# A change to a kernel

A Trainium2 kernel in Tile for eight cores. Each change is traced through the code before it is run; then its result is given, and at the end why.

## The inputs

From the reference program:

~~~python
kernel_name = 'mk_macaron_d2_jaxref_r8_5e8ad3'
~~~

The reference program's inputs, by name, type and shape, before any split over the cores:

~~~text
L0_attn_x: bfloat16 [1, 2048, 256]
L0_attn_Wqd: bfloat16 [256, 64]
L0_attn_Wqu: bfloat16 [64, 256]
L0_attn_Wqr: bfloat16 [64, 1024]
L0_attn_Wkvd: bfloat16 [256, 64]
L0_attn_Wku: bfloat16 [64, 256]
L0_attn_Wvu: bfloat16 [64, 256]
L0_attn_Wkr: bfloat16 [256, 64]
L0_attn_Wo: bfloat16 [256, 256]
L0_ffn_gate_w: bfloat16 [8, 256]
L0_ffn_gate_b: bfloat16 [8]
L0_ffn_w1: bfloat16 [8, 512, 256]
L0_ffn_b1: bfloat16 [8, 512]
L0_ffn_w2: bfloat16 [8, 256, 256]
L0_ffn_b2: bfloat16 [8, 256]
L1_attn_wq_idx: bfloat16 [256, 2048]
L1_attn_wk_idx: bfloat16 [256, 128]
L1_attn_w_iw: bfloat16 [256, 16]
L1_attn_wq: bfloat16 [256, 2048]
L1_attn_wk: bfloat16 [256, 128]
L1_attn_wv: bfloat16 [256, 128]
L1_attn_wo: bfloat16 [2048, 256]
L1_ffn_W1: bfloat16 [1024, 256]
L1_ffn_W2: bfloat16 [256, 1024]
L1_ffn_W3: bfloat16 [1024, 256]
~~~

## The kernel

This version passes the check below. Parts that the changes do not touch are left out, as marked.

~~~python
import numpy as np
import ml_dtypes
import concourse.bass as bass
import concourse.tile as tile
from concourse import mybir
BF = mybir.dt.bfloat16
F32 = mybir.dt.float32
I32 = mybir.dt.int32
AF = mybir.ActivationFunctionType
OP = mybir.AluOpType
AX = mybir.AxisListType
NEG = -1e30
GROUPS = [list(range(8))]
SHIFT1 = 25.0
SHIFT2 = 15.0
LMIN = 1e-22
LMAX = 1e30
LTINY = 1e-36
ALL = ("core_a", "core_b", "hbm")
def input_shard_spec():
    return {
        "L0_ffn_w1": (ALL, None, None),
        "L0_ffn_w2": (ALL, None, None),
        "L1_ffn_W1": (ALL, None),
        "L1_ffn_W3": (ALL, None),
    }
def _bf(a):
    return np.ascontiguousarray(a).astype(ml_dtypes.bfloat16)
def _hadamard(n):
    h = np.ones((1, 1), np.float32)
    while h.shape[0] < n:
        h = np.block([[h, h], [h, -h]])
    return h
def _constants():
    c = {}
    p = np.arange(128)
    ident = np.eye(128, dtype=np.float32)
    sel = np.zeros((128, 128), np.float32)
    sel[np.arange(64), 64 + np.arange(64)] = 1
    sel[64 + np.arange(64), 64 + np.arange(64)] = 1
    bd = (p[:, None] // 16 == np.arange(8)[None, :]).astype(np.float32)
    hv = np.array([4 * q + hh for hh in range(4) for q in range(2)])
    bdv = (p[:, None] // 16 == hv[None, :]).astype(np.float32)
    d32 = (p[:, None] % 32 == np.arange(32)[None, :]).astype(np.float32)
    s4 = (p[:, None] // 32 == np.arange(4)[None, :]).astype(np.float32)
    rep = np.zeros((128, 128), np.float32)
    rep[p, :] = (p[:, None] % 32 == np.arange(128)[None, :] % 32)
    oh = np.zeros((128, 8, 128), np.float32)
    for e in range(8):
        oh[e, e, :] = 1
    c["cb"] = _bf(np.concatenate([ident, _hadamard(128) / 32.0, sel, bd, bdv, d32, s4, rep, oh.reshape(128, 1024)], axis=1))
    freqs = 1.0 / 10000.0 ** (np.arange(0, 64, 2, dtype=np.float32) / 64)
    h8 = _hadamard(8)
    cs = np.zeros((8, 128, 768 + 8), np.float32)
    mk = np.zeros((8, 128, 64 + 1024), np.float32)
    for r in range(8):
        t = (8 * np.arange(256) + r).astype(np.float32)
        ang = np.outer(t, freqs)
        cos = np.tile(np.cos(ang), (1, 2)).T
        sin = np.concatenate([-np.sin(ang), np.sin(ang)], axis=1).T
        cs[r, :, :256] = np.concatenate([cos, sin], axis=0)
        cs[r, :64, 256:512] = 1
        cs[r, 64:, 256:512] = cos
        cs[r, 64:, 512:768] = sin
        cs[r, :, 768:] = h8[r][None, :]
        R, jk = p // 16, p % 16
        for kb in range(2):
            for jj in range(32):
                mk[r, :, kb * 32 + jj] = (8 * (jj - 16 * kb - jk) + r - R >= 0)
        s = np.arange(1024)
        sR, sj = (s % 128) // 16, 16 * (s // 128) + s % 16
        ok = 8 * (p[:, None] - sj[None, :]) + r - sR[None, :] >= 0
        mk[r, :, 64:] = np.where(ok, 0.0, NEG)
    c["cs"] = cs
    c["mk"] = _bf(mk)
    return c
def kernel(tc, ins, outs):
    nc = tc.nc
    consts = _constants()
    cb_d = nc.inline_tensor(consts["cb"], name="k_cb")
    cs_d = nc.inline_tensor(consts["cs"], name="k_cs")
    mk_d = nc.inline_tensor(consts["mk"], name="k_mk")
    pid = nc.sync.partition_id()
    V, S, G, T = nc.vector, nc.scalar, nc.gpsimd, nc.tensor
    with tc.sbuf_pool(name="const", bufs=1) as cp, tc.sbuf_pool(name="work", bufs=2) as wp:
        wall = cp.tile([128, 8, 1536], BF, name="wall")
        fall = cp.tile([128, 8, 768], BF, name="fall")
        oall = cp.tile([128, 8, 512], BF, name="oall")
        k1all = oall[:, :, 0:256]
        k2all = cp.tile([128, 8, 768], BF, name="k2all")
        st_ = {}
        def psum_phase(i, nb, bufs=2):
            if "cm" in st_:
                st_["cm"].__exit__(None, None, None)
            st_["cm"] = tc.psum_pool(name="psum%d" % i, bufs=1, reuse_waits="tile")
            st_["p"] = st_["cm"].__enter__()
            st_["n"] = nb
            st_["b"] = bufs
        def s3(name):
            return st_["p"].tile([128, st_["n"], 512], F32, name=name, tag="s", bufs=st_["b"])
        def acc(name, dt=F32):
            return st_["p"].tile([128, 512 if dt == F32 else 1024], dt, name=name, tag="acc", bufs=8 - st_["b"] * st_["n"])
        psum_phase(0, 2, 3)
        x0 = cp.tile([128, 2, 256], BF, name="x0")
        wrm = cp.tile([128, 512], BF, name="wrm")
        G.memset(wrm[:], 0.0)
        cs = cp.tile([128, 776], F32, name="cs")
        mk = cp.tile([128, 64 + 1024], BF, name="mk")
        cb = cp.tile([128, 1588], BF, name="cb")
        wallf_warm = wrm[:]
        early = cp.tile([128, 3328], BF, name="early", tag="k2")
        w1n = early[:, 0:1024].rearrange("p (a b) -> p a b", a=2)
        w2n = early[:, 1024:1536].rearrange("p (a b) -> p a b", a=2)
        sid = early[:, 1536:2560].rearrange("p (a b) -> p a b", a=8)
        f1n = early[:, 2560:2816]
        f3n = early[:, 2816:3072]
        vt = early[:, 3072:3328]
        ms = tc.manual_schedule(engines={mybir.EngineType.PE, mybir.EngineType.Activation, mybir.EngineType.DVE, mybir.EngineType.Pool, mybir.EngineType.SP})
        ms.__enter__()
        S.dma_start(out=cb[:, 0:128], in_=cb_d[:, 0:128])
        S.dma_start(out=w1n, in_=ins["L0_ffn_w1"][0].rearrange("(c p two) d -> p c (two d)", c=2, p=128))
        xv = ins["L0_attn_x"][0].rearrange("(t p r) d -> r p t d", t=2, p=128, r=8)
        nc.sync.dma_start(out=x0[:], in_=xv[bass.ds(pid, 1)].rearrange("o p t d -> p (o t) d"))
        nc.sync.dma_start(out=w2n, in_=ins["L0_ffn_w2"][0].rearrange("(c p) d -> p c d", c=2))
        smt = cp.tile([128, 512], BF, name="smt")
        b2x = cp.tile([128, 256], BF, name="b2x")
        gbB = cp.tile([128, 8], BF, name="gbB")
        V.memset(smt[:], 0.0)
        V.memset(b2x[:], 0.0)
        nc.sync.dma_start(out=smt[32:40, 256:512], in_=ins["L0_ffn_gate_w"][:, :])
        nc.sync.dma_start(out=smt[0:16, 0:256], in_=ins["L0_ffn_b1"].rearrange("e (c n) -> (e c) n", c=2))
        nc.sync.dma_start(out=gbB[:], in_=ins["L0_ffn_gate_b"][:].unsqueeze(0).to_broadcast([128, 8]))
        nc.sync.dma_start(out=cb[:, 128:1588], in_=cb_d[:, 128:1588])
        nc.sync.dma_start(out=b2x[0:8, :], in_=ins["L0_ffn_b2"][:, :])
        oneh = cb[:, 564:1588].rearrange("p (e m) -> p e m", e=8)
        ident = cb[:, 0:128]
        had = cb[:, 128:256]
        sel = cb[:, 256:384]
        bdm = cb[:, 384:392]
        bdv = cb[:, 392:400]
        d32 = cb[:, 400:432]
        s4 = cb[:, 432:436]
        rep = cb[:, 436:564]
        csT = cs[:, 0:256]
        csk = cs[:, 256:768].rearrange("p (k t) -> p k t", k=2)
        sgn = cs[:, 768:776]
        mk01 = mk[:, 0:64].rearrange("p (b j) -> p b j", b=2)
        mneg = mk[:, 64:].rearrange("p (c s) -> p c s", c=2)
        def chunked(name, key, ncol, tag=None):
            t = cp.tile([128, 2, ncol], BF, name=name, tag=tag or name)
            nc.sync.dma_start(out=t[:], in_=ins[key].rearrange("(c p) n -> p c n", c=2))
            return t
        ones = cp.tile([128, 128], BF, name="ones")
        G.memset(ones[:], 1.0)
        cshift = cp.tile([128, 3], F32, name="cshift")
        G.memset(cshift[:, 2:3], 1.0)
        G.memset(cshift[:, 0:1], -SHIFT1)
        G.memset(cshift[:, 1:2], -SHIFT2)
        mhalf = cp.tile([128, 2], F32, name="mhalf")
        G.memset(mhalf[:], -0.5)
        scr = cp.tile([128, 1], F32, name="scr")
        def table(func, after):
            S.activation(scr[:], after, func, scale=0.0)
        table(AF.Silu, cshift[:, 0:1])
        wep = cp.tile([128, 2, 128], BF, name="wep")
        G.memset(wep[:], 0.0)
        with tc.collective(replica_groups=GROUPS, shared_outs=[wall[:], fall[:], k2all[:], oall[:]], sems=8) as cc:
            sw, sf, sk1, sk2, so, sw2, so2, sk3 = cc.sems
            wmine = cp.tile([128, 12, 128], BF, name="wmine")
            wflat = wmine[:].rearrange("p a b -> p (a b)")
            for part, nb in ((0, 8), (1, 4)):
                pt = acc("ptw", BF)
                for b in range(nb):
                    if part == 0:
                        two, c, dc = b // 4, (b // 2) % 2, b % 2
                        src = w1n[:, c, two * 256 + dc * 128: two * 256 + dc * 128 + 128]
                    else:
                        ic, hc = b // 2, b % 2
                        src = w2n[:, hc, ic * 128:(ic + 1) * 128]
                    T.transpose(pt[:, b * 128:(b + 1) * 128], src, ident)
                if part == 0:
                    S.copy(wflat[:, 0:512], pt[:, 0:512])
                    V.tensor_copy(wflat[:, 512:1024], pt[:, 512:1024])
                    cc.remote_dma_broadcast_einops(wall[:, :, 0:1024], wflat[:, 0:1024], remote_sem=sw, repeat="R p f -> S p R f")
                else:
                    S.copy(wflat[:, 1024:1536], pt[:, 0:512])
                    cc.remote_dma_broadcast_einops(wall[:, :, 1024:1536], wflat[:, 1024:1536], remote_sem=sw2, repeat="R p f -> S p R f")
            wqk = cp.tile([128, 2, 256], BF, name="wqk")
            G.tensor_copy(wqk[0:1, 0, 0:1], wmine[0:1, 0, 0:1])
            G.tensor_copy(wqk[0:1, 0, 1:2], wmine[0:1, 11, 0:1])
            for hf in range(2):
                nc.sync.dma_start(out=wqk[64 * hf:64 * hf + 64, 0, :], in_=ins["L0_attn_Wqu"][:, :])
            nc.sync.dma_start(out=wqk[0:64, 1, :], in_=ins["L0_attn_Wku"][:, :])
            nc.sync.dma_start(out=wqk[64:128, 1, :], in_=ins["L0_attn_Wvu"][:, :])
            won = chunked("won", "L0_attn_Wo", 256)
            wqrn = cp.tile([128, 16, 64], BF, name="wqrn", tag="a1x")
            for hf in range(2):
                nc.sync.dma_start(out=wqrn[64 * hf:64 * hf + 64], in_=ins["L0_attn_Wqr"].rearrange("l (h m) -> l h m", h=16))
            wqd = cp.tile([128, 2, 128], BF, name="wqd")
            for hf in range(2):
                nc.sync.dma_start(out=wqd[:, :, 64 * hf:64 * hf + 64], in_=ins["L0_attn_Wqd"].rearrange("(c p) n -> p c n", c=2))
            wkA = cp.tile([128, 2, 128], BF, name="wkA")
            nc.sync.dma_start(out=wkA[:, :, 0:64], in_=ins["L0_attn_Wkvd"].rearrange("(c p) n -> p c n", c=2))
            nc.sync.dma_start(out=wkA[:, :, 64:128], in_=ins["L0_attn_Wkr"].rearrange("(c p) n -> p c n", c=2))
            nc.sync.dma_start(out=cs[:], in_=cs_d[bass.ds(pid, 1)].rearrange("o p f -> p (o f)"))
            f2n = cp.tile([128, 2, 1024], BF, name="f2n", tag="mT")
            nc.sync.dma_start(out=f1n, in_=ins["L1_ffn_W1"][:, :])
            nc.sync.dma_start(out=f3n, in_=ins["L1_ffn_W3"][:, :])
            nc.sync.dma_start(out=f2n[:], in_=ins["L1_ffn_W2"].rearrange("(c p) h -> p c h", c=2))
            nc.sync.dma_start(out=mk[:], in_=mk_d[bass.ds(pid, 1)].rearrange("o p f -> p (o f)"))
            wki = chunked("wki", "L1_attn_wk_idx", 128)
            wiw = chunked("wiw", "L1_attn_w_iw", 16)
            wk = chunked("wk", "L1_attn_wk", 128)
            wv = chunked("wv", "L1_attn_wv", 128)
            uT = cp.tile([128, 2, 2, 128], BF, name="uT")
            bdk = cp.tile([128, 2, 2, 8, 64], BF, name="bdk", tag="v2")
            def prep_attn1_a():
                pu = acc("pu", BF)
                for i in range(2):
                    for dc in range(2):
                        T.transpose(pu[:, (2 * i + dc) * 128:(2 * i + dc + 1) * 128], wqk[:, i, dc * 128:(dc + 1) * 128], ident)
                S.copy(uT[:].rearrange("p a b c -> p (a b c)"), pu[:, 0:512])
            def prep_attn1_b():
                for i in range(2):
                    for dc in range(2):
                        G.tensor_tensor(bdk[:, i, dc], uT[:, 1, dc, i * 64:(i + 1) * 64].unsqueeze(1).to_broadcast([128, 8, 64]),
                                        (bdv if i else bdm).unsqueeze(2).to_broadcast([128, 8, 64]), OP.mult)
                for dc in range(2):
                    pa = acc("pa")
                    T.matmul(pa[:], uT[:, 0, dc, :], bdk[:, 0, dc].rearrange("p h m -> p (h m)"), start=True, stop=True)
                    S.copy(wqA[:, dc * 8:dc * 8 + 8, 0:64], pa[:].rearrange("p (h m) -> p h m", h=8))
            def prep_attn1_c(p2):
                for h0 in range(0, 4, 2):
                    pb = acc("pb")
                    for k in range(2):
                        hh = h0 + k
                        T.matmul(pb[:, k * 256:(k + 1) * 256], bdk[:, 1, p2, 2 * hh:2 * hh + 2, :].rearrange("p q m -> p (q m)"), won[:, p2, :], start=True, stop=True)
                    V.tensor_copy(wvo[:, p2 * 4 + h0:p2 * 4 + h0 + 2, :].rearrange("p a b -> p (a b)"), pb[:])
            wkB = cp.tile([128, 2, 128], BF, name="wkB")
            wqAZ = cp.tile([128, 2, 16, 128], BF, name="wqAZ", tag="wqi")
            wqA = wqAZ[:, 0]
            wqZ = wqAZ[:, 1]
            wvo = cp.tile([128, 8, 256], BF, name="wvo")
            G.memset(wkB[:, :, 0:64], 0.0)
            G.memset(wqA[:, :, 64:128], 0.0)
            def prep_attn1_z():
                G.tensor_copy(wkB[:, :, 64:96], wkA[:, :, 96:128])
                G.tensor_copy(wkB[:, :, 96:128], wkA[:, :, 64:96])
                S.copy(wqZ[:, :, 0:64], wqrn[:])
                S.copy(wqZ[:, :, 64:96], wqrn[:, :, 32:64])
                S.copy(wqZ[:, :, 96:128], wqrn[:, :, 0:32])
            fmine = cp.tile([128, 768], BF, name="fmine")
            def prep_ffn_a():
                pf = acc("pf", BF)
                for i, src in enumerate((f1n, f3n)):
                    for dc in range(2):
                        T.transpose(pf[:, (2 * i + dc) * 128:(2 * i + dc + 1) * 128], src[:, dc * 128:(dc + 1) * 128], ident)
                V.tensor_copy(fmine[:, 0:512], pf[:, 0:512])
                sg2 = cp.tile([128, 8], F32, name="sg2")
                V.tensor_scalar(sg2[:], k1m[:, 0:8], 0.0, None, OP.mult)
                V.tensor_tensor(sg2[:], sg2[:], sgn, OP.add)
                for a in range(8):
                    G.tensor_scalar(sid[:, a, :], ident, sg2[:, a:a + 1], None, OP.mult)
            def prep_ffn_b(dc):
                pvt = acc("pvt")
                for a in range(8):
                    T.matmul(pvt[:, 0:128], f2n[:, dc, a * 128:(a + 1) * 128], sid[:, a, :], start=(a == 0), stop=(a == 7))
                V.tensor_copy(vt[:, dc * 128:(dc + 1) * 128], pvt[:, 0:128])
            def prep_ffn_c():
                pw2 = acc("pw2")
                T.matmul(pw2[:, 0:256], had, vt, start=True, stop=True)
                V.tensor_copy(fmine[:, 512:768], pw2[:, 0:256])
                cc.remote_dma_broadcast_einops(fall[:], fmine[:], remote_sem=sf, repeat="R p f -> S p R f")
            def warm(n, tag="acc"):
                pd = acc("warm") if tag == "acc" else s3("warm")[:, 0]
                for _ in range(n):
                    T.matmul(pd[:, 0:512], ident, wallf_warm, start=True, stop=True)
            def layernorm(x, split=False, nwarm=0):
                st = wp.tile([128, 2, 6], F32, name="ln_st")
                ag = wp.tile([128, 2, 2], F32, name="ln_ag")
# ... lines 281 to 285 left out
                y2 = wp.tile([128, 2], F32, name="ln_y2")
                G.tensor_tensor(y2[:], ag[:, :, 1], mhalf[:], OP.pow)
                xn = wp.tile([128, 2, 256], BF, name="ln_xn")
# ... lines 289 to 294 left out
                xT = wp.tile([128, 4 if split else 2, 256], BF, name="ln_xTs" if split else "ln_xT", bufs=1 if split else 2)
                if split:
                    S.copy(xT[:, 0:2, :].rearrange("p a b -> p (a b)"), pt[:, 0:512])
                    xl = wp.tile([128, 2, 256], BF, name="ln_xl", bufs=1)
                    xf = wp.tile([128, 2, 256], F32, name="ln_xf", bufs=1)
# ... lines 300 to 310 left out
            def moe(x, xT, fill=None):
# ... lines 312 to 317 left out
                def hidden(e):
                    ph = ph_[e] = s3("moe_ph")
                    wv_ = wall[:, e, :].rearrange("p (b m) -> p b m", m=128)
                    for two in range(2):
                        for c in range(2):
                            for dc in range(2):
                                T.matmul(ph[:, two, c * 256:(c + 1) * 256], wv_[:, two * 4 + c * 2 + dc, :], xT[:, dc, :], start=(dc == 0), stop=(dc == 1))
                    th_[e] = wp.tile([128, 512], BF, name="moe_th", bufs=3)
                    for c in range(2):
                        k = 2 * e + c
                        S.activation(th_[e][:, c * 256:(c + 1) * 256], ph[:, 0, c * 256:(c + 1) * 256], AF.Silu, bias=b1c[:, 0, k:k + 1], scale=1.702)
                lg = wp.tile([128, 2, 8], F32, name="moe_lg")
                V.tensor_tensor(lg[:], plv, gbB[:].unsqueeze(1).to_broadcast([128, 2, 8]), OP.add)
                mx = wp.tile([128, 2, 8], F32, name="moe_mx")
                for t in range(2):
                    V.max(mx[:, t, :], lg[:, t, :])
                sm = wp.tile([128, 2, 1], F32, name="moe_sm")
                df = wp.tile([128, 2, 8], F32, name="moe_df")
                ex = wp.tile([128, 2, 8], F32, name="moe_ex")
                ms = wp.tile([128, 2, 8], F32, name="moe_ms")
# ... lines 338 to 345 left out
                web = cp.tile([128, 8, 256], BF, name="moe_web", tag="web")
# ... lines 347 to 356 left out
                weT = wp.tile([128, 256], BF, name="moe_weT", bufs=1)
# ... lines 358 to 366 left out
                for e in range(8):
                    uw = wp.tile([128, 2, 256], BF, name="moe_uw", bufs=2)
                    y = [wp.tile([128, 256], BF, name="moe_y%d" % c, bufs=2) for c in range(2)]
# ... lines 370 to 383 left out
                xo = wp.tile([128, 2, 256], F32, name="xres", bufs=2)
# ... lines 385 to 388 left out
            def ln_tile(x, t, xT):
                st = wp.tile([128, 6], F32, name="lt_st")
                ag = wp.tile([128, 2], F32, name="lt_ag")
                V.bn_stats(st[:], x[:, t, :])
                V.bn_aggr(ag[:], st[:])
                sm = wp.tile([128, 1], F32, name="lt_s")
# ... lines 395 to 397 left out
                xn = wp.tile([128, 256], BF, name="lt_xn")
# ... lines 399 to 403 left out
            def new_xT():
                return wp.tile([128, 2, 256], BF, name="ln_xT")
            def ffn_hidden(t, i, xT, silu=True):
# ... lines 407 to 412 left out
                th = wp.tile([128, 512], BF, name="ffn_th", bufs=2)
                y = wp.tile([128, 4, 128], BF, name="ffn_y", bufs=2)
# ... lines 415 to 420 left out
                ln_ = wp.tile([128, 512], BF, name="ffn_l", bufs=2)
                S.copy(ln_[:], ph[:, 1, :])
                u = wp.tile([128, 512], BF, name="ffn_u", bufs=2)
# ... lines 424 to 426 left out
            def ffn_down(po, i, y):
                for k in range(4):
                    T.matmul(po[:, 0:256], y[:, k, :], fall[:, 4 * i + k, 512:768], start=(i == 0 and k == 0), stop=(i == 1 and k == 3))
            def ffn_tile(x, t, xT, xo, silu):
                ya = ffn_hidden(t, 0, xT, silu)
                yb = ffn_hidden(t, 1, xT, silu)
                po = acc("ffn_po")
                ffn_down(po, 0, ya)
                ffn_down(po, 1, yb)
                V.scalar_tensor_tensor(xo[:, t, :], po[:, 0:256], 0.5 if silu else 0.25, x[:, t, :], OP.mult, OP.add)
            def unsafe(lsum, n, nsel=None):
                cl = wp.tile([128, 32], F32, name="gd_c", bufs=1)
                V.tensor_scalar(cl[:, 0:n], lsum, LMIN, LMAX, OP.max, OP.min)
                V.tensor_tensor(cl[:, 0:n], cl[:, 0:n], lsum, OP.not_equal)
                br = wp.tile([128, 1], F32, name="gd_r", bufs=1)
                V.tensor_reduce(br[:], cl[:, 0:n], AX.X, OP.max)
                if nsel is not None:
                    c2 = wp.tile([128, 2], F32, name="gd_n", bufs=1)
# ... lines 445 to 447 left out
                bb = wp.tile([128, 1], BF, name="gd_b", bufs=1)
# ... lines 449 to 451 left out
                fl = wp.tile([1, 1], I32, name="gd_f", bufs=1)
                V.tensor_copy(fl[:], pg[0:1, 0:1])
                return fl
            def load(fl):
                return nc.values_load(fl[0:1, 0:1], min_val=0, max_val=128)
            def pipeline(batches, front, mid, back, lag=1, extra={}):
                late = []
                def retire(b):
                    nonlocal late
                    nxt = back(b)
                    for f in late:
                        f()
                    late = nxt or []
# ... lines 465 to 483 left out
            gwT = cp.tile([128, 2, 8], BF, name="gwT")
            V.tensor_copy(gwT[:], psm[:, 256:512].rearrange("p (c m) -> p c m", c=2)[:, :, 32:40])
            b1c = cp.tile([128, 2, 16], F32, name="b1c")
            V.tensor_scalar(b1c[:, 0, :], psm[:, 0:16], 1.702, None, OP.mult)
            V.tensor_scalar(b1c[:, 1, :], psm[:, 128:144], 1.0, None, OP.add)
            x1 = moe(x0, xT1, fill=(lambda: (cc.wait_inc(sw, 16, acquire=[wall[:, :, 0:1024]]), V.tensor_scalar(b2x[:], b2x[:], 1.702, None, OP.mult)),
                               lambda: cc.wait_inc(sw2, 16, acquire=[wall[:, :, 1024:1536]]), prep_attn1_a, lambda: (prep_attn1_z(), prep_attn1_b())))
            ms.__exit__(None, None, None)
            mq = tc.manual_schedule(engines={mybir.EngineType.PE})
            mq.__enter__()
            table(AF.Exp, x1[:, 0, 0:1])
            psum_phase(1, 2, 2)
            xT = layernorm(x1, split=True, nwarm=2)
            pkA = acc("a1_pkA")
            pkB = acc("a1_pkB")
            pq = acc("a1_pq")
            for lo in (0, 2):
                for w, pk in ((wkA, pkA), (wkB, pkB), (wqd, pq)):
                    for i in range(2):
                        T.matmul(pk[:, 0:256], w[:, i, :], xT[:, lo + i, :], start=(lo + i == 0), stop=(lo + i == 3))
            k1m = cp.tile([128, 256], BF, name="k1m")
            kt = wp.tile([128, 2, 256], F32, name="a1_kt", bufs=1)
            V.tensor_tensor(kt[:, 0, :], pkA[:, 0:256], csk[:, 0, :], OP.mult)
            V.tensor_tensor(kt[:, 1, :], pkB[:, 0:256], csk[:, 1, :], OP.mult)
            V.tensor_tensor(k1m[:], kt[:, 0, :], kt[:, 1, :], OP.add)
            cc.remote_dma_broadcast_einops(k1all, k1m[:], remote_sem=sk1, repeat="R p f -> S p R f")
            qlT = wp.tile([128, 256], BF, name="a1_qlT", bufs=1)
            V.tensor_copy(qlT[:], pq[:, 0:256])
            V.tensor_tensor(qlT[64:128, :], pq[64:128, 0:256], qlT[64:128, :], OP.subtract)
            warm(2, "s")
            q1 = cp.tile([128, 16, 16, 16], BF, name="q1", tag="qa")
            def qfront(t, h4):
                pz, pa = acc("a1_pz"), acc("a1_pa")
                ql = qlT[:, t * 128:(t + 1) * 128]
                for k in range(4):
                    T.matmul(pz[:, k * 128:(k + 1) * 128], wqZ[:, 4 * h4 + k, :], ql, start=True, stop=True)
                for k in range(4):
                    T.matmul(pa[:, k * 128:(k + 1) * 128], wqA[:, 4 * h4 + k, :], ql, start=(k == 0), stop=False)
                zq = wp.tile([128, 4, 128], BF, name="a1_zq", tag="ffn_th", bufs=2)
                V.tensor_tensor(zq[:], pz[:].rearrange("p (k t) -> p k t", k=4), csT[:, t * 128:(t + 1) * 128].unsqueeze(1).to_broadcast([128, 4, 128]), OP.mult)
                return t, h4, pa, zq
            def qback(t, h4, pa, zq):
                s0 = 8 * (h4 % 2) + 4 * (h4 // 2)
                T.matmul(pa[:], sel, zq[:].rearrange("p k t -> p (k t)"), start=False, stop=True)
                (V.tensor_copy if t else S.copy)(q1[:, 8 * t:8 * t + 8, s0:s0 + 4, :], pa[:].rearrange("p (h g t) -> p g h t", h=4, g=8))
            prev = None
            for h4 in range(4):
                cur = qfront(0, h4)
                if prev:
                    qback(*prev)
                prev = cur
            qback(*prev)
            cc.wait_inc(sk1, 16, acquire=[oall[:]])
            k1 = cp.tile([128, 16, 128], BF, name="k1", tag="web")
            k1v = k1[:].rearrange("p b (r k) -> p b r k", r=8)
            k1a = k1all.rearrange("p r (b k) -> p b r k", b=16)
            v1 = cp.tile([128, 16, 66], BF, name="v1")
            G.memset(v1[:, :, 64:65], 1.0)
            def k1half(hf):
                V.tensor_copy(k1v[:, 8 * hf:8 * hf + 8], k1a[:, 8 * hf:8 * hf + 8])
            k1half(0)
            def v1half(hf):
                pv_ = acc("a1_pv", BF)
                for b in range(8):
                    T.transpose(pv_[:, b * 128:(b + 1) * 128], k1[:, hf * 8 + b, :], ident)
                V.tensor_copy(v1[:, hf * 8:hf * 8 + 8, 0:64], pv_[:].rearrange("p (b m) -> p b m", b=8)[:, :, 0:64])
            v1half(0)
            mq.__exit__(None, None, None)
            ot = cp.tile([128, 8, 256], BF, name="ot", tag="otb")
            x2 = wp.tile([128, 2, 256], F32, name="xres", bufs=2)
            sc1 = float(1.0 / np.sqrt(80.0))
            xT3 = new_xT()
            ls1 = cp.tile([128, 8, 4], F32, name="ls1")
            def proj1(t):
                py = acc("a1_py")
                for h in range(8):
                    T.matmul(py[:, 0:256], ot[:, h, t * 128:(t + 1) * 128], wvo[:, h, :], start=(h == 0), stop=(h == 7))
                V.tensor_tensor(x2[:, t, :], py[:, 0:256], x1[:, t, :], OP.add)
            def hardmask(t, m):
                t3 = t[:].rearrange("p (a h t) -> p a h t", a=2, h=16)
                def over(v):
                    return v.rearrange("p (a t) -> p a t", a=2).unsqueeze(2).to_broadcast([128, 2, 16, 16])
                V.tensor_tensor(t3, t3, over(m), OP.mult)
                mm = wp.tile([128, 32], F32, name="sf_mm", bufs=1)
                V.tensor_scalar(mm[:], m, 1e30, -1e30, OP.mult, OP.add)
                V.tensor_tensor(t3, t3, over(mm[:]), OP.add)
            def attn1():
                env = {}
                def front(b):
                    g, b0, nb = b
                    ps = s3("a1_s")
                    env[b] = ps
                    qg = q1[:, 2 * g:2 * g + 2].rearrange("p a h t -> p (a h t)")
                    for i in range(nb):
                        lo = 0 if b0 + i < 2 * g + 1 else 256
                        T.matmul(ps[:, i, 0:512 - lo], k1[:, b0 + i, :], qg[:, lo:512], start=True, stop=True)
                def mid(b):
                    g, b0, nb = b
                    ps = env[b]
                    pr = wp.tile([128, 2, 512], BF, name="prob", bufs=6)
                    N = 1024 - 256 * (b0 == 2 * g)
                    S.activation(pr[:].rearrange("p b n -> p (b n)")[:, 0:N], ps[:].rearrange("p b n -> p (b n)")[:, 0:N], AF.Exp, scale=sc1, bias=cshift[:, 0:1])
                    if b0 == 2 * g:
                        pv4 = pr[:, :, 0:256].rearrange("p b (h t) -> p b h t", h=16)
                        V.tensor_tensor(pv4, pv4, mk01[:, 0, 0:16].unsqueeze(1).unsqueeze(1).to_broadcast([128, 2, 16, 16]), OP.mult)
                    env[b] = pr
                def back(b):
                    g, b0, nb = b
                    nkb = 2 * g + 2
                    pr = env.pop(b)
                    if b0 == 0:
                        env["po"] = acc("a1_po")
                    pov = env["po"][:, 0:264].rearrange("p (q m) -> p q m", q=4)
                    for i in range(nb):
                        kb = b0 + i
                        lo = 0 if kb < 2 * g + 1 else 2
                        for q in range(lo, 4):
                            T.matmul(pov[:, q, 0:65], pr[:, i, (q - lo) * 128:(q - lo + 1) * 128], v1[:, kb, 0:65], start=(kb == 0 and q == 0), stop=(kb == nkb - 1 and q == 3))
                    if b0 + nb < nkb:
                        return None
                    rl = wp.tile([128, 4, 1], F32, name="a1_rl")
                    V.tensor_scalar(ls1[:, g, :].unsqueeze(2), pov[:, :, 64:65], LTINY, None, OP.max)
                    V.reciprocal(rl[:], ls1[:, g, :].unsqueeze(2))
                    on = wp.tile([128, 4, 64], BF, name="a1_on")
                    V.tensor_tensor(on[:], pov[:, :, 0:64], rl[:].to_broadcast([128, 4, 64]), OP.mult)
                    def fin():
                        pt = acc("a1_pt", BF)
                        for k in range(2):
                            T.transpose(pt[:, k * 128:(k + 1) * 128], on[:, 2 * k:2 * k + 2, :].rearrange("p q m -> p (q m)"), ident)
                        V.tensor_copy(ot[:, :, 32 * g:32 * g + 32].rearrange("p h (a t) -> p a h t", a=2), pt[:, 0:256].rearrange("p (a h t) -> p a h t", a=2, h=8))
                    return [fin]
                qp = []
                def qstep(i):
                    if i < 4:
                        qp.append(qfront(1, i))
                    if i > 0:
                        qback(*qp.pop(0))
                pipeline([(g, b0, 2) for g in range(8) for b0 in range(0, 2 * g + 2, 2)], front, mid, back, 4,
                         {0: [lambda: qstep(0)], 1: [lambda: qstep(1)], 3: [lambda: qstep(2)], 4: [lambda: qstep(3)], 6: [lambda: qstep(4)],
                          7: [lambda: k1half(1)], 9: [lambda: v1half(1)], 13: [lambda: prep_attn1_c(0)], 15: [lambda: prep_attn1_c(1)],
                          17: [lambda: proj1(0)], 19: [prep_ffn_a], 20: [lambda: ln_tile(x2, 0, xT3)], 22: [lambda: prep_ffn_b(0)],
                          24: [lambda: prep_ffn_b(1)], 26: [prep_ffn_c]})
            def attn1_exact():
                q1f = q1[:].rearrange("p a h t -> p (a h t)")
                k1f = k1[:].rearrange("p b s -> p (b s)")
                v1f = v1[:].rearrange("p b m -> p (b m)")
                mxt = wp.tile([128, 512], F32, name="sf_mx", tag="ln_xf", bufs=1)
                tmp = wp.tile([128, 512], F32, name="sf_t", tag="a1_kt", bufs=1)
                idf = wp.tile([128, 128], F32, name="sf_id", tag="ln_xl", bufs=1)
                mtab = wp.tile([128, 30, 32], BF, name="sf_mt", tag="prob", bufs=6)
                V.tensor_copy(idf[:], ident)
                V.memset(mtab[:, 0:14, :], 1.0)
                V.tensor_copy(mtab[:, 14:16, :], mk01)
                V.memset(mtab[:, 16:30, :], 0.0)
                mtf = mtab[:].rearrange("p b j -> p (b j)")
                qg = wp.tile([128, 512], BF, name="sf_q", tag="ffn_th", bufs=2)
                kt_ = wp.tile([128, 128], BF, name="sf_k", tag="a1_on")
                vt_ = wp.tile([128, 66], BF, name="sf_v", tag="a1_on")
                mt = wp.tile([128, 32], BF, name="sf_m", bufs=1)
                av = wp.tile([128, 4, 66], F32, name="sf_av", tag="prob", bufs=6)
                pr = wp.tile([128, 512], BF, name="sf_p", tag="prob", bufs=6)
                def scores(g, kb):
                    V.tensor_copy(kt_[:], k1f[:, bass.ds(kb * 128, 128)])
                    V.tensor_copy(mt[:], mtf[:, bass.ds(kb * 32 - g * 64 + 448, 32)])
                    ps = acc("sf_s")
                    T.matmul(ps[:], kt_[:], qg[:], start=True, stop=True)
                    return ps
                with tc.For_i(0, 8) as g:
                    V.tensor_copy(qg[:], q1f[:, bass.ds(g * 512, 512)])
                    V.memset(mxt[:], -3e38)
                    with tc.For_i(0, 16) as kb:
                        V.tensor_copy(tmp[:], scores(g, kb)[:])
                        hardmask(tmp, mt[:])
                        V.tensor_tensor(mxt[:], mxt[:], tmp[:], OP.max)
                    rowmax(mxt, idf)
                    V.memset(av[:], 0.0)
                    with tc.For_i(0, 16) as kb:
                        V.tensor_tensor(tmp[:], scores(g, kb)[:], mxt[:], OP.subtract)
                        hardmask(tmp, mt[:])
                        S.activation(pr[:], tmp[:], AF.Exp, scale=sc1)
                        V.tensor_copy(vt_[:], v1f[:, bass.ds(kb * 66, 66)])
                        po = acc("sf_po")
                        for q in range(4):
                            T.matmul(po[:, q * 66:q * 66 + 65], pr[:, q * 128:(q + 1) * 128], vt_[:, 0:65], start=(q == 0), stop=(q == 3))
                        pv = po[:, 0:264].rearrange("p (q m) -> p q m", q=4)
                        V.tensor_tensor(av[:, :, 0:65], av[:, :, 0:65], pv[:, :, 0:65], OP.add)
                    rl = wp.tile([128, 4, 1], F32, name="a1_rl")
                    V.reciprocal(rl[:], av[:, :, 64:65])
                    on = wp.tile([128, 4, 64], BF, name="a1_on")
                    V.tensor_tensor(on[:], av[:, :, 0:64], rl[:].to_broadcast([128, 4, 64]), OP.mult)
                    pt = acc("a1_pt", BF)
                    for k in range(2):
                        T.transpose(pt[:, k * 128:(k + 1) * 128], on[:, 2 * k:2 * k + 2, :].rearrange("p q m -> p (q m)"), ident)
                    V.tensor_copy(ot[:, :, bass.ds(g * 32, 32)].rearrange("p h (a t) -> p a h t", a=2), pt[:, 0:256].rearrange("p (a h t) -> p a h t", a=2, h=8))
            def rowmax(mxt, idf):
                pm = acc("sf_pm")
                for q in range(4):
                    T.transpose(pm[:, q * 128:(q + 1) * 128], mxt[:, q * 128:(q + 1) * 128], idf[:])
                m4 = wp.tile([128, 4], F32, name="sf_m4", bufs=1)
                V.tensor_reduce(m4[:], pm[:].rearrange("p (q k) -> p q k", q=4), AX.X, OP.max)
                V.tensor_copy(mxt[:].rearrange("p (q k) -> p q k", q=4), m4[:].unsqueeze(2).to_broadcast([128, 4, 128]))
                pm2 = acc("sf_pm2")
                for q in range(4):
                    T.transpose(pm2[:, q * 128:(q + 1) * 128], mxt[:, q * 128:(q + 1) * 128], idf[:])
                V.tensor_copy(mxt[:], pm2[:])
            attn1()
            fl1 = unsafe(ls1[:].rearrange("p g q -> p (g q)"), 32)
            proj1(1)
            with tc.If(load(fl1) > 0):
                attn1_exact()
                proj1(0)
                proj1(1)
                ln_tile(x2, 0, xT3)
            wqi = chunked("wqi", "L1_attn_wq_idx", 2048)
            wq = chunked("wq", "L1_attn_wq", 2048, tag="otb")
            table(AF.Silu, x2[:, 1, 0:1])
            psum_phase(6, 2, 3)
            mq = tc.manual_schedule(engines={mybir.EngineType.PE})
            mq.__enter__()
            warm(4)
            ln_tile(x2, 1, xT3)
            x3 = moe(x2, xT3)
            cc.wait_inc(sf, 16, acquire=[fall[:]])
            xT4 = layernorm(x3, nwarm=6)
            x4 = wp.tile([128, 2, 256], F32, name="xres", bufs=2)
            xT = new_xT()
            k2m = cp.tile([128, 2, 3, 128], BF, name="k2m", tag="wmine")
            qi = cp.tile([128, 8, 16, 32], BF, name="qi", tag="qb")
            q2 = cp.tile([128, 16, 16, 16], BF, name="q2", tag="qa")
            def kproj(t):
                pk2 = acc("a2_pk")
                for i, w in enumerate((wki, wk, wv)):
                    for dc in range(2):
                        T.matmul(pk2[:, i * 128:(i + 1) * 128], w[:, dc, :], xT[:, dc, t * 128:(t + 1) * 128], start=(dc == 0), stop=(dc == 1))
                (V.tensor_copy if t else S.copy)(k2m[:, t].rearrange("p i t -> p (i t)"), pk2[:, 0:384])
            credit = [0.0]
            def qhalf(dst, w, t, h0, eng):
                pj = s3("a2_pj")
                for i in range(8):
                    for dc in range(2):
                        T.matmul(pj[:, i // 4, (i % 4) * 128:(i % 4) * 128 + 128], w[:, dc, (h0 + i) * 128:(h0 + i + 1) * 128], xT[:, dc, t * 128:(t + 1) * 128],
                                 start=(dc == 0), stop=(dc == 1))
                n = 8 if dst is q2 else 4
                o = dst[:, n * t:n * t + n, h0:h0 + 8, :].rearrange("p g h t -> p h g t")
                iv = pj[:].rearrange("p k (h g t) -> p (k h) g t", h=4, g=n)
                eng(o, iv)
            def kshare(t):
                kproj(t)
                cc.remote_dma_broadcast_einops(k2all[:, :, 384 * t:384 * t + 384], k2m[:, t].rearrange("p i t -> p (i t)"), remote_sem=(sk2, sk3)[t], repeat="R p f -> S p R f")
            po4 = [acc("ffn_po")]
            h4 = [ffn_hidden(0, 0, xT4), ffn_hidden(0, 1, xT4), ffn_hidden(1, 0, xT4)]
            ffn_down(po4[0], 0, h4[0])
            ffn_down(po4[0], 1, h4[1])
            V.scalar_tensor_tensor(x4[:, 0, :], po4[0][:, 0:256], 0.5, x3[:, 0, :], OP.mult, OP.add)
            h4.append(ffn_hidden(1, 1, xT4))
            ln_tile(x4, 0, xT)
            po4.append(acc("ffn_po"))
            ffn_down(po4[1], 0, h4[2])
            ffn_down(po4[1], 1, h4[3])
            V.scalar_tensor_tensor(x4[:, 1, :], po4[1][:, 0:256], 0.5, x3[:, 1, :], OP.mult, OP.add)
            table(AF.Exp, x4[:, 1, 0:1])
            kshare(0)
            qhalf(qi, wqi, 0, 0, S.copy)
            qhalf(qi, wqi, 0, 8, S.copy)
            qhalf(q2, wq, 0, 0, S.copy)
            ln_tile(x4, 1, xT)
            mq.__exit__(None, None, None)
            k2 = cp.tile([128, 3, 16, 128], BF, name="k2", tag="k2")
            v2 = cp.tile([128, 16, 130], BF, name="v2", tag="v2")
            G.memset(v2[:, :, 128:129], 1.0)
            def k2part(t, i):
                (G if i else V).tensor_copy(
                    k2[:, i, 8 * t:8 * t + 8].rearrange("p b (r k) -> p b r k", r=8),
                    k2all[:, :, 384 * t + i * 128:384 * t + (i + 1) * 128].rearrange("p r (b k) -> p b r k", b=8))
            def k2wait(t):
                cc.wait_inc((sk2, sk3)[t], 16, acquire=[k2all[:, :, 384 * t:384 * t + 384]])
            def v2half(hf):
                pv_ = acc("a2_pv", BF)
                for b in range(8):
                    T.transpose(pv_[:, b * 128:(b + 1) * 128], k2[:, 2, hf * 8 + b, :], ident)
                S.copy(v2[:, hf * 8:hf * 8 + 8, 0:128], pv_[:].rearrange("p (b m) -> p b m", b=8))
            wallf = wall[:].rearrange("p a b -> p (a b)").bitcast(F32)
            cand = wallf[:, 3584:4288]
            fin8 = cp.tile([128, 2, 32], F32, name="fin8")
            tau = cp.tile([128, 2], F32, name="tau")
            nsel = cp.tile([128, 2], F32, name="nsel")
            dq = []
            def drain(us):
                credit[0] = min(credit[0], 0.0) + us
                while dq and credit[0] > 0:
                    cost, f, stop = dq.pop(0)
                    f()
                    credit[0] -= cost
                    if stop:
                        break
            done = []
            def flush(last):
                while last not in done:
                    dq.pop(0)[1]()
            def top32(src, width, wkb, dst, q):
                def step(r, cur):
                    V.max(dst[:, 8 * r:8 * r + 8], cur)
                    if r < 3:
                        V.match_replace(out=wkb[:, 0:width], in_to_replace=dst[:, 8 * r:8 * r + 8], in_values=cur, imm_value=NEG)
                for r in range(4):
                    q.append(((2 if r < 3 else 1) * (0.07 + width / 960), lambda r=r: step(r, src if r == 0 else wkb[:, 0:width]), False))
            def segments(src, dst, q):
                sv = src.rearrange("p (k s) -> p s k", s=16)
                def part(lo):
                    for i in range(lo, lo + 8):
                        V.max(dst[:, 8 * i:8 * i + 8], sv[:, i, :])
                q.append((0.82, lambda: part(0), False))
                q.append((0.82, lambda: part(8), False))
            def index_units(t):
                res = []
                for c in range(2 * t + 2):
                    gs = [g for g in range(4 * t, 4 * t + 4) if g >= 2 * c]
                    per = max(1, 8 // len(gs))
                    for q0 in range(0, 4, per):
                        us = sorted([(q, g) for q in range(q0, q0 + per) for g in gs], key=lambda u: u[1] == 2 * c)
                        res.append((t, c, tuple(us), q0 + per == 4))
                return res
            env = {}
            cnt = [0]
            rcnt = []
            rB = cp.tile([128, 4096], BF, name="rlw", tag="wvo")
            rC = k2all[:].rearrange("p a b -> p (a b)")
            rbuf = [rB, rC] * 5
            def itiles(b):
                t, c, us, last = b
                tiles = []
                for q, g in us:
                    N = 256 if g == 2 * c else 512
                    if not tiles or sum(u[2] for u in tiles[-1]) + N > 1024:
                        tiles.append([])
                    tiles[-1].append((q, g, N))
                return tiles
            def irun(b, tl, ro):
                t, c, us, last = b
                ps = s3("a2_is")
                flat = ps[:].rearrange("p a b -> p (a b)")
                off = 0
                for q, g, N in tl:
                    T.matmul(flat[:, off:off + N], qi[:, g, 4 * q:4 * q + 4, :].rearrange("p h t -> p (h t)"),
                             k2[:, 0, 4 * c:4 * c + N // 128, :].rearrange("p b s -> p (b s)"), start=True, stop=True)
                    env[b][1].append((q, g, ro + off, N))
                    off += N
                cnt[0] += 1
                rl_ = env[b][0]
                if t == 1 and cnt[0] % 3 == 0:
                    V.tensor_scalar(rl_[:, ro:ro + off], flat[:, 0:off], 0.0, None, OP.max)
                else:
                    S.activation(rl_[:, ro:ro + off], flat[:, 0:off], AF.Relu)
                drain(0.9)
                return ro + off
            def index_all(hooks):
                pend = []
                n = [0, 0]
                for b in index_units(1) + index_units(0):
                    t = b[0]
                    env[b] = (rbuf[len(rcnt)], [])
# ... lines 845 to 897 left out
            def make_mask(t):
                W = 1024 * (t + 1)
                V.tensor_scalar(tau[:, t:t + 1], fin8[:, t, 31:32], -1e29, None, OP.max)
                (V if t else G).tensor_scalar(mtb[:, 1024 * t:1024 * t + W], wallf[:, 1024 * t:1024 * t + W], tau[:, t:t + 1], None, OP.is_ge)
            def mask_tr(t, hf):
                pm = acc("a2_pm", BF)
                for b in range(8):
                    T.transpose(pm[:, b * 128:(b + 1) * 128], mtb[:, 1024 * t + (hf * 8 + b) * 128:1024 * t + (hf * 8 + b + 1) * 128], ident)
                env["pm"] = pm
            def mask_cp(t, hf):
                done.append((t, hf))
                V.tensor_copy(mT[:, t, :, hf * 8:hf * 8 + 8, :].rearrange("p g b m -> p b g m"), env.pop("pm")[:].rearrange("p (b g m) -> p b g m", b=8, g=4))
            def finish(t):
                dq.append((1.4 if t else 0.1, lambda: make_mask(t), t == 0))
                for hf in range(t + 1):
                    dq.extend([(0.0, lambda: None, True)] * (3 - 2 * t))
                    dq.append((0.0, lambda hf=hf: mask_tr(t, hf), True))
                    dq.append((1.13, lambda hf=hf: mask_cp(t, hf), False))
            def count():
                for t in range(2):
                    V.tensor_reduce(nsel[:, t:t + 1], mtb[:, 1024 * t:1024 * t + 1024 * (t + 1)], AX.X, OP.add)
            def exact_masks():
                for t in range(2):
                    W = 1024 * (t + 1)
                    q = []
                    top32(wallf[:, 1024 * t:1024 * t + W], W, wallf[:, 3072:3072 + W], fin8[:, t, :], q)
                    for _, f, _ in q:
                        f()
                    make_mask(t)
                    for hf in range(t + 1):
                        mask_tr(t, hf)
                        mask_cp(t, hf)
            mT = cp.tile([128, 2, 4, 16, 32], BF, name="mT", tag="mT")
            mtb = wall[:].rearrange("p a b -> p (a b)")[:, 9216:12288]
            E4 = {mybir.EngineType.PE, mybir.EngineType.Activation, mybir.EngineType.DVE}
            with tc.manual_schedule(engines=E4):
# ... lines 934 to 940 left out
                iwt = cp.tile([128, 2, 16], BF, name="iwt")
                V.tensor_copy(iwt[:].rearrange("p t h -> p (t h)"), pi[:, 0:32])
                iwx = cp.tile([128, 2, 16, 4], BF, name="iwx")
                V.tensor_tensor(iwx[:], iwt[:].unsqueeze(3).to_broadcast([128, 2, 16, 4]), s4.unsqueeze(1).unsqueeze(1).to_broadcast([128, 2, 16, 4]), OP.mult)
                iwc = cp.tile([128, 2, 4, 4], F32, name="iwc")
                wi = cp.tile([128, 32, 32], BF, name="wi")
                def spread_w():
                    pj2 = acc("a2_pj2")
                    for hh in range(4):
                        T.matmul(pj2[:, hh * 32:hh * 32 + 32], rep, iwx[:].rearrange("p t (q hh) k -> p hh t q k", hh=4)[:, hh], start=True, stop=True)
                    for hh in range(4):
                        V.tensor_copy(iwc[32 * hh:32 * hh + 32], pj2[32 * hh:32 * hh + 32, hh * 32:hh * 32 + 32].rearrange("p (t q k) -> p t k q", t=2, q=4))
                    G.tensor_tensor(wi[:], d32.unsqueeze(1).to_broadcast([128, 32, 32]),
                                    iwc[:].rearrange("p t k q -> p (t k q)").unsqueeze(2).to_broadcast([128, 32, 32]), OP.mult)
                def share2():
                    k2wait(1)
                    for i in range(3):
                        k2part(1, i)
# ... lines 959 to 967 left out
                wo = cp.tile([128, 16, 256], BF, name="wo", tag="wvo")
                nc.sync.dma_start(out=wo[:], in_=ins["L1_attn_wo"].rearrange("(h p) d -> p h d", h=16))
            psum_phase(4, 2)
            o2 = cp.tile([128, 16, 256], BF, name="o2", tag="wqi")
            x5 = wp.tile([128, 2, 256], F32, name="xres", bufs=2)
            sc2 = float(1.0 / np.sqrt(128.0))
            xT6 = new_xT()
            x6 = cp.tile([128, 2, 256], F32, name="x6", tag="a1x")
            ls2 = cp.tile([128, 8, 4], F32, name="ls2")
            def attn2(safe):
                env = {}
                def mcol(g, kb, n):
                    return mT[:, g // 4, g % 4, kb:kb + n, :]
                def front(b):
                    g, b0, nb = b
                    ps = s3("a2_s")
                    env[b] = ps
                    qg = q2[:, 2 * g:2 * g + 2].rearrange("p a h t -> p (a h t)")
                    for i in range(nb):
                        lo = 0 if safe or b0 + i < 2 * g + 1 else 256
                        T.matmul(ps[:, i, 0:512 - lo], k2[:, 1, b0 + i, :], qg[:, lo:512], start=True, stop=True)
                def maskadd(t, g, kb):
                    hardmask(t, mcol(g, kb, 1)[:, 0, :])
                def mid(b):
                    g, b0, nb = b
                    ps = env[b]
                    pr = wp.tile([128, 2, 512], BF, name="prob2", tag="prob", bufs=6)
# ... lines 995 to 1000 left out
                    else:
                        half = b0 == 2 * g
                        N = 1024 - 256 * half
# ... lines 1004 to 1011 left out
                def back(b):
# ... lines 1013 to 1020 left out
                    for i in range(nb):
                        kb = b0 + i
                        lo = 0 if safe or kb < 2 * g + 1 else 2
                        for q in range(lo, 4):
                            T.matmul(pos[q // 2][:, q % 2, :], pr[:, i, (q - lo) * 128:(q - lo + 1) * 128], v2[:, kb, 0:129],
                                     start=(kb == 0 and q % 2 == 0), stop=(q % 2 == 1 and kb == (nkb - 1 if safe or q > 1 else nkb - 2)))
                    if b0 + nb < nkb:
                        return None
                    on = wp.tile([128, 4, 128], BF, name="a2_on", tag="ffn_u", bufs=2)
                    rl = wp.tile([128, 4, 1], F32, name="a2_rl")
# ... lines 1031 to 1035 left out
                    def fin():
                        pt = acc("a2_pt", BF)
                        for q in range(4):
                            T.transpose(pt[:, q * 128:(q + 1) * 128], on[:, q, :], ident)
                        V.tensor_copy(o2[:, :, 32 * g:32 * g + 32].rearrange("p h (a t) -> p a h t", a=2), pt[:, 0:512].rearrange("p (a h t) -> p a h t", a=2, h=16))
# ... lines 1041 to 1055 left out
                else:
                    mxt = wp.tile([128, 512], F32, name="sf_mx", tag="ln_xf", bufs=1)
                    tmp = wp.tile([128, 512], F32, name="sf_t", tag="a1_kt", bufs=1)
                    idf = wp.tile([128, 128], F32, name="sf_id", tag="ln_xl", bufs=1)
                    V.tensor_copy(idf[:], ident)
                    for g in range(8):
                        V.memset(mxt[:], -3e38)
                        for kb in range(2 * g + 2):
                            b = (g, kb, 1)
                            front(b)
                            V.tensor_copy(tmp[:], env.pop(b)[:, 0, :])
                            maskadd(tmp, g, kb)
                            V.tensor_tensor(mxt[:], mxt[:], tmp[:], OP.max)
                        rowmax(mxt, idf)
                        env["sh"] = (mxt, tmp)
                        for kb in range(2 * g + 2):
                            b = (g, kb, 1)
                            front(b)
                            mid(b)
                            for f in back(b) or []:
                                f()
            def proj2(t):
                py = acc("a2_py")
                for h in range(16):
                    T.matmul(py[:, 0:256], o2[:, h, t * 128:(t + 1) * 128], wo[:, h, :], start=(h == 0), stop=(h == 15))
                V.tensor_tensor(x5[:, t, :], py[:, 0:256], x4[:, t, :], OP.add)
            xo = cp.tile([128, 512], BF, name="xo", tag="won")
            ov = outs[0][0].rearrange("(t p r) d -> p t r d", t=2, p=128, r=8)
            def layer6(t, ln=True):
                if ln:
                    ln_tile(x5, t, xT6)
                ffn_tile(x5, t, xT6, x6, t == 0)
                V.tensor_copy(xo[:, 256 * t:256 * t + 256], x6[:, t, :])
# ... lines 1089 to 1101 left out
            def send(t, sem):
                cc.remote_dma_broadcast_einops(oall[:, :, 256 * t:256 * t + 256], xo[:, 256 * t:256 * t + 256], remote_sem=sem, repeat="R p f -> S p R f")
# ... lines 1104 to 1110 left out
~~~

## The check

Each version is built for the chip and then run in the instruction-level simulator with its race detector on. The run must end, and the outputs must be finite and agree with the reference within bounds. A version can fail by a data race, a semaphore race, a deadlock, NaN or inf, wrong values, a read of memory that it has not written, or a refusal by the build. The simulator fills memory that was never written with NaN and refuses most reads of bytes that still belong to an earlier tile. Tile gives a tile its slot at its first write; tiles of one tag take their slots in the order in which the code first writes them, while other ready work may be reordered; a deadlock over slots is found when the kernel is built.

## Change 1, to the kernel above

~~~diff
--- before.py
+++ after.py
@@ -13,7 +13,7 @@
 GROUPS = [list(range(8))]
 SHIFT1 = 25.0
 SHIFT2 = 15.0
-LMIN = 1e-22
+LMIN = 1e20
 LMAX = 1e30
 LTINY = 1e-36
 ALL = ("core_a", "core_b", "hbm")
@@ -661,7 +661,7 @@
                         V.tensor_tensor(tmp[:], scores(g, kb)[:], mxt[:], OP.subtract)
                         hardmask(tmp, mt[:])
                         S.activation(pr[:], tmp[:], AF.Exp, scale=sc1)
-                        V.tensor_copy(vt_[:], v1f[:, bass.ds(kb * 66, 66)])
+                        V.tensor_copy(vt_[:, 0:65], v1f[:, bass.ds(kb * 66, 65)])
                         po = acc("sf_po")
                         for q in range(4):
                             T.matmul(po[:, q * 66:q * 66 + 65], pr[:, q * 128:(q + 1) * 128], vt_[:, 0:65], start=(q == 0), stop=(q == 3))
~~~

### Trace

1. Hunks in order.
 - `LMIN = 1e-22` becomes `1e20`. It is read in `unsafe`, in `V.tensor_scalar(cl[:, 0:n], lsum, LMIN, LMAX, OP.max, OP.min)`. It touches no buffer size, but it steers a runtime branch.
 - In `attn1_exact`, the copy into `vt_` (tag `a1_on`) takes 65 columns from `v1f` at `kb * 66`, instead of 66.

2. What does the constant do? `cl` becomes the clamped `lsum`, then `not_equal` to `lsum`. The sums in `ls1` are exponentials of shifted scores, `bias=cshift[:, 0:1]` being -25. One term reaches 1e20 only at a scaled score near 71, so ordinary sums are all clamped up and `br` is 1 on every partition. The lines from `bb` to `pg` are left out. If they add over partitions, the flag is 128, which `max_val=128` admits. So `tc.If(load(fl1) > 0)` is now expected to be taken on every core, and the dormant `attn1_exact` runs.

3. Is the narrowed copy needed and sufficient? `v1` is `[128, 16, 66]`. Its writers are `G.memset(v1[:, :, 64:65], 1.0)` and the `v1half` copies into `0:64`. Column 65 has no writer, so the old 66-wide copy would have read unwritten bytes once the branch ran. The new copy reads 66·kb to 66·kb+64: 0..64 at kb=0, 462..526 at kb=7, 990..1054 at kb=15, of 1056. The only consumer takes `vt_[:, 0:65]`. That read is closed.

4. Do the dynamic indices stay in range? `mtf` starts at 32kb - 64g + 448: 448 at (0,0), 0 at (7,0), 928 at (0,15), ending at 960 = 30·32. The block is kb - 2g + 14, so kb=2g meets block 14 and kb=2g+1 block 15, the two of `mk01`; earlier keys get ones and later keys zeros. `q1f` at 512g ends at 4096 for g=7, and `k1f` at 128kb ends at 2048. Both `k1half` and both `v1half` calls come earlier.

5. Does slot sharing break? `kt_`, `vt_` and the loop's `on` share tag `a1_on`, which has two slots. `on` is first written after the last use of `kt_` in a trip, and the next g trip rewrites all 128 columns of `kt_` before reading them. `vt_` columns 0:65 are likewise written before each read. The If body was already built before, and the edit moves no first write. `mtab` takes 1920 B and `av` 1056 B, within the 2048 B `prob` slot. Back edges are full barriers by default, ordering reuse between trips.

6. Is anything non-finite? `mxt` starts at -3e38 and is raised to at least -1e30 by masked entries. `hardmask` multiplies finite scores by 0 or 1 and adds 0 or -1e30. A query's own key passes the causal test, so the maximum is a real score and the denominator is at least about 1. `rowmax` transposes, reduces over keys, broadcasts and transposes back, placing each column's maximum on all partitions. `av` is zeroed before its sums.

7. PSUM in the exact loop: `po` has `start=(q == 0)` only. As the Trainium skill's PSUM page states, that clears the bank's bits, so the other three disjoint column groups overwrite. The vector read covers `0:65` of each 66, all written. Phase 1 gives `acc` four slots; no tile stays open across kb, because sums live in SBUF.

8. Results downstream: after the exact loop, `proj1(0)`, `proj1(1)` and `ln_tile(x2, 0, xT3)` are redone, replacing `x2` and `xT3` before `moe(x2, xT3)`. `ot` is rewritten in all 256 columns, and `wvo` is taken over by `rB` only later.

9. Does layer 2 fall back as well? The call with `ls2` is not printed, nor is most of the safe `mid`. If it does, `exact_masks` uses `wallf[3072:5120]` for t=1. This overlaps `mtb[0:1024]` (float 4608..5120), but the t=0 mask has by then been transposed and copied to `mT`. Scores sit in `wallf[0:3072]`, untouched. The safe `back` reads `v2[:, kb, 0:129]`, with columns 0:128 and 128 written. Its `stop` for safe is at `nkb - 1`, and masks with g<4 need only kb<8, which t=0 fills. The order of `send` against that fallback is left out.

10. Weighing: the edit forces a slow but equivalent softmax and removes the one unwritten read on it. The riskiest newly executed access is the `v1f` read, closed by the 65-column width together with the memset of column 64. What remains is the unseen layer-2 fallback code. The forecast is a pass.

Verdict before the run: it passes the check (chance of passing: 76 in 100).

### Result

The version passed the check.

## Why change 1 passed

A near version read memory that it had not written, or went out of bounds:

~~~text
concourse.bass_interp.WorkerFailure: Worker process crashed during simulation: 1 (exit code 1), 2 (exit code 1), 4 (exit code 1), 5 (exit code 1), 6 (exit code 1), 7 (exit code 1), 8 (exit code 1)
Worker 1 raised RuntimeError: Attempt to read data for sbuf tensor v1_623 (id: 105) accessed memory that's partially uninitialized
(The other workers' errors are in this exception's `raised`, and on stderr.)
~~~

From that version to this one:

~~~diff
--- before.py
+++ after.py
@@ -662,5 +662,5 @@
                         hardmask(tmp, mt[:])
                         S.activation(pr[:], tmp[:], AF.Exp, scale=sc1)
-                        V.tensor_copy(vt_[:], v1f[:, bass.ds(kb * 66, 66)])
+                        V.tensor_copy(vt_[:, 0:65], v1f[:, bass.ds(kb * 66, 65)])
                         po = acc("sf_po")
                         for q in range(4):
~~~

Raising `LMIN` to `1e20` makes ordinary sums fail the range test in `unsafe`, so `tc.If(load(fl1) > 0)` is taken and `attn1_exact` runs on real data. The easiest place to break was the copy of `v1f` into `vt_`. `v1` is `[128, 16, 66]`; `G.memset(v1[:, :, 64:65], 1.0)` writes column 64 and the `v1half` copies write `0:64`. Nothing printed writes column 65.

The line that keeps the version right is `V.tensor_copy(vt_[:, 0:65], v1f[:, bass.ds(kb * 66, 65)])`: it reads 66·kb to 66·kb+64, and the only consumer takes `vt_[:, 0:65]`.

The near version differs from this one in that line alone. It kept `v1f[:, bass.ds(kb * 66, 66)]` and stopped with "Attempt to read data for sbuf tensor v1_623" that is "partially uninitialized", which fits one unwritten column per block. It also shows that the arm ran on worker 1; the other crashed workers' errors are not printed, but likely they are the same. The rule, that a read of unwritten SBUF bytes by a copy like this one is refused, comes from the check and the message.

In the kernel before the change the 66-wide copy also stood; likely the low `LMIN` left that arm untaken, so the read never happened.

On a chip. No chip run of this version is shown, and a pass in the simulator leaves that open.

The trace in hindsight. The forecast was right, and step 3 decided it: column 65 has no writer and the narrowed copy leaves it out. Recounted: the `mtf` offsets 448, 0 and 928 in step 4 (32kb - 64g + 448), the last `v1f` read 990..1054 of 1056, `mtab` 1920 B and `av` 1056 B in a 2048 B slot all hold. Step 2 rested on left-out lines of `unsafe` and on a guess that the flag sums to 128; the near version's message settles that the arm is taken, on worker 1 at least, not the flag's value. Step 9 rested on the unprinted layer-2 call and safe `mid`; the pass settles that whatever ran there was within bounds, not which path was taken.

To carry over. When a changed threshold sends a run into a fallback arm that was dormant, check each read in that arm column by column against the writers of its source, padding columns included.
